# A change to a kernel

A Trainium2 kernel in raw Bass. Each change is traced through the code before it is run; then its result is given, and at the end why.

## The inputs

The reference program's inputs, by name, type and shape:

~~~text
x: float32 [4, 256, 256]
ctx_768: float32 [4, 4096, 192]
L0_xattn_Wq: float32 [256, 1024]
L0_xattn_Wk: float32 [192, 1024]
L0_xattn_Wv: float32 [192, 1024]
L0_xattn_Wo: float32 [1024, 256]
L0_xattn_bo: float32 [256]
L0_attn_q_w: float32 [256, 256]
L0_attn_k_w: float32 [256, 256]
L0_attn_v_w: float32 [256, 256]
L0_attn_Wq: float32 [16, 16, 16]
L0_attn_Wk: float32 [16, 16, 16]
L0_attn_g_w: float32 [256, 256]
L0_attn_g_b: float32 [256]
L0_attn_base_decay_logits: float32 [16, 16]
L0_attn_out_w: float32 [256, 256]
L0_attn_out_b: float32 [256]
L0_attn_ln_g: float32 [256]
L0_attn_ln_b: float32 [256]
L0_ffn_gate_w: float32 [8, 256]
L0_ffn_w1: float32 [8, 256, 256]
L0_ffn_b1: float32 [8, 256]
L0_ffn_w2: float32 [8, 256, 256]
L0_ffn_b2: float32 [8, 256]
L0_ffn_w3: float32 [8, 256, 256]
L0_ffn_b3: float32 [8, 256]
L0_ffn_sw1: float32 [512, 256]
L0_ffn_sw2: float32 [512, 256]
L0_ffn_sw3: float32 [256, 512]
~~~

## The kernel

This version passes the check below. Parts that the changes do not touch are left out, as marked.

~~~python
import concourse.bass as bass
from concourse import mybir
from contextlib import ExitStack
F32 = mybir.dt.float32
F32R = mybir.dt.float32r
ALU = mybir.AluOpType
ACT = mybir.ActivationFunctionType
AX = mybir.AxisListType
P = 128
DM = 256
ROWS = 256
RT = ROWS // P
KEYS = 4096
CTX = 192
HEADS = 16
DH = 64
CH = 512
NC = KEYS // CH
KT = CH // P
QH = 4
NG = HEADS // QH
EPS = 1e-5
MROW = 64
M2 = 96
def cross_attention(nc, nb, top, d):
    ctx = ExitStack()
    with ctx:
        def sb(name, shape, dt=F32):
            return ctx.enter_context(nc.sbuf_tensor(name, shape, dt))
        def sem(name):
            return ctx.enter_context(nc.semaphore(name))
        x1, ident, ones = top["x1"], top["ident"], top["ones"]
        NR = nb * RT
        C = sb("C", [P, 3, KEYS], F32R)
        craw = sb("craw", [P, 2, CH])
        KH = sb("KH", [P, 2, NC, CH], F32R)
        KL = sb("KL", [P, 2, NC, CH], F32R)
        V = sb("V", [P, NC * KT, QH * DH])
        PR = sb("PR", [P, 2, KT * ROWS])
# ... lines 40 to 44 left out
        Q1 = sb("Q1", [P, 2, 2, ROWS], F32R)
        Q2 = sb("Q2", [P, 2, 2, ROWS], F32R)
# ... lines 47 to 49 left out
        nmx = sb("nmx", [P, 2, RT])
# ... lines 51 to 65 left out
        ps = ctx.enter_context(nc.psum_tensor("ps1", [P, 8, 512], F32))
        psS, psK, psA, psO, psV, psM = ps[:, 0:2, :], ps[:, 2, :], ps[:, 3:5, :], ps[:, 5, :], ps[:, 6, :], ps[:, 7, :]
        x_in, c_in, wraw_in = sem("x_in"), sem("c_in"), sem("wraw_in")
        whi, wlo, wst, xst, xn_in = sem("whi"), sem("wlo"), sem("wst"), sem("xst"), sem("xn_in")
# ... lines 70 to 73 left out
        wq_in = [sem(f"wq_in{i}") for i in range(2)]
        wo_in = [sem(f"wo_in{i}") for i in range(2)]
        wv_in = sem("wv_in")
        k_ps, k_hi, k_lo = sem("k_ps"), sem("k_hi"), sem("k_lo")
        a_ps, a_max = sem("a_ps"), sem("a_max")
        s_ps, p_ready, pv_done = sem("s_ps"), sem("p_ready"), sem("pv_done")
        acc_done, fold_done = sem("acc_done"), sem("fold_done")
        o_sb = sem("o_sb")
        l_ps, rl_ready, out_ps, x_added = sem("l_ps"), sem("rl_ready"), sem("out_ps"), sem("x_added")
        q_ps, q_sb, q_hi, q_ready = sem("q_ps"), sem("q_sb"), sem("q_hi"), sem("q_ready")
        m_ready, m_ps, m_row = sem("m_ready"), sem("m_ps"), sem("m_row")
        v_ps, v_sb = sem("v_ps"), sem("v_sb")
        ln = norm_sems(sem, "n1")
        HS = 2 * 2 * NC
        V_JOB = {}
# ... lines 89 to 91 left out
        V_FIRST = sum(late for _, late in V_JOB.values())
        def loops(eng, quad):
            with eng.Fori(0, nb) as b:
                with eng.Fori(0, NG - 1) as g:
                    quad(b * NG + g, b, g, False)
                quad(b * NG + (NG - 1), b, NG - 1, True)
        block = ctx.enter_context(nc.Block())
        @block.sync
        def _(sp):
            def load_ctx(b, c, buf):
                sp.dma_start(crawb[buf], d["ctx"][bass.ds(b, 1), c].rearrange("o p t n -> p (o t) n")).then_inc(craw_in[buf], 16)
            def load_wk(p, slot):
                sp.dma_start(wk[:, slot, :, :].bitcast(F32), d["wk_split"][bass.ds(p, 1)].rearrange("o p t m -> p (o t) m")).then_inc(wk_in[slot], 16)
            def load_wq(p, slot):
                sp.dma_start(wq[:, slot, :, :], d["wq"][bass.ds(p, 1)].rearrange("o p t m -> p (o t) m")).then_inc(wq_in[slot], 16)
            def load_wo(p, slot):
                sp.dma_start(wo[:, slot, :, :], d["wo"][bass.ds(p, 1)].rearrange("o p h m -> p (o h) m")).then_inc(wo_in[slot], 16)
            def load_wv(g):
                sp.dma_start(wv[:].bitcast(F32), d["wv_split"][bass.ds(g, 1)].rearrange("o p t m -> p (o t) m")).then_inc(wv_in, 16)
            def load_xnT(b):
                sp.dma_start(xnT[:], d["xnT"][bass.ds(b, 1)].rearrange("o p t n -> p (o t) n")).then_inc(xn_in, 16)
            sp.dma_start(xin, d["x"]).then_inc(x_in, 16)
            sp.dma_start(rawk, d["wk"]).then_inc(wraw_in, 16)
            load_ctx(0, 0, 0)
            load_ctx(0, 1, 1)
            sp.dma_start(ident[:], d["ident"]).then_inc(c_in, 16)
            sp.dma_start(bo[:], d["bo"]).then_inc(c_in, 16)
            for p in range(2):
# ... lines 120 to 133 left out
            for b in range(nb):
                sp.dma_start(d["xnT"][b], xnT_all[:, :, b * ROWS:b * ROWS + ROWS]).then_inc(xst, 16)
            sp.wait_ge(xst, 16 * nb)
            load_xnT(0)
            load_wo(NC - 1, 1)
            load_wo(0, 0)
            for c in range(2, NC):
                sp.wait_ge(cready, c - 1)
                load_ctx(0, c, c % 2)
            def quad(it, b, g, last):
                for pi in range(2):
                    p = it * 2 + pi
                    of_next = lambda k: (g * 2 + pi + k) % (HEADS // 2)
                    sp.wait_ge(k_ps, NC * p + NC)
                    load_wk(of_next(2), pi)
                    sp.wait_ge(q_ps, p + 1)
                    load_wq(of_next(2), pi)
                    if pi == 1:
                        sp.wait_ge(v_ps, it * 16 + 16)
                        load_wv((g + 1) % NG)
                    if last and pi == 0:
                        sp.wait_ge(q_ps, p + 2)
                        load_xnT((b + 1) % nb)
                        for c in range(NC):
                            sp.wait_ge(cready, b * NC + NC + c)
                            load_ctx((b + 1) % nb, c, 0)
                    sp.wait_ge(out_ps, 2 * p + 3)
                    load_wo(of_next(1), (pi + 1) % 2)
            loops(sp, quad)
        @block.tensor
        def _(pe):
            bank = lambda r: ps[:, r % 4, :]
            pe.wait_ge(c_in, 32)
            transpose_rows(pe, ln, NR, lambda r: x1[:, RT + r, :], bank, ident)
            pe.wait_ge(ln["t_sb"], NR)
            def split_product(out, stationary, moving):
                for i, (w, c) in enumerate([(0, 0), (0, 1), (2, 0), (1, 2), (3, 2)]):
                    mm = pe.matmul(out, stationary(w, c), moving(w, c), start=(i == 0), stop=(i == 4))
                return mm
            def project_q(slot):
                for t in range(2):
                    mm = pe.matmul(psM[:, 0:ROWS], wq[:, slot, t, :], xnT[:, t, :], start=(t == 0), stop=(t == 1))
                mm.then_inc(q_ps, 1)
            def project_k(slot, c):
                split_product(psK, lambda w, _: wk[:, slot, w, :], lambda _, k: C[:, k, c * CH:c * CH + CH]).then_inc(k_ps, 1)
            def guess(slot, h, c):
                for t in range(RT):
                    pe.matmul(psA[:, t, :], Q1[:, slot, h, t * P:t * P + P], KH[:, h, c, :],
                              start=True, stop=True).then_inc(a_ps, 1)
            def project_v(u):
                for k in range(2):
                    t = 2 * u + k
                    mm = split_product(psV[:, k * 256:k * 256 + 256], lambda _, c: C[:, c, t * P:t * P + P],
                                       lambda w, _: wv[:, w, :])
                mm.then_inc(v_ps, 1)
            def scores(slot, h, c):
                for k in range(KT):
                    out = psS[:, k // 2, (k % 2) * ROWS:(k % 2) * ROWS + ROWS]
                    pe.matmul(out, KH[:, h, c, k * P:k * P + P], Q1[:, slot, h, :], start=True, stop=False)
                    mm = pe.matmul(out, KL[0:M2, h, c, k * P:k * P + P], Q2[0:M2, slot, h, :], start=False, stop=True)
                mm.then_inc(s_ps, 1)
            def weighted_sum(hd, h, c):
                for k in range(KT):
                    half = k % 2
                    mm = pe.matmul(psO[half * DH:half * DH + DH, h * ROWS:h * ROWS + ROWS], V[:, c * KT + k, hd * DH:hd * DH + DH],
                                   PR[:, h, k * ROWS:k * ROWS + ROWS],
                                   start=(c == 0 and k < 2 and h == 0), stop=(c == NC - 1 and k >= 2), skip_group_check=True)
                mm.then_inc(pv_done, 1)
            def row_sums():
                for h in range(2):
                    for t in range(RT):
                        mm = pe.matmul(psM[:, 2 * h + t:2 * h + t + 1], accf[:, h, t * P:t * P + P], ones[:, 0:1], start=True, stop=True)
                mm.then_inc(l_ps, 1)
            def project_out(slot, h):
                for t in range(RT):
                    mm = pe.matmul(psM[:, t * DM:t * DM + DM], Ot[:, h, t * P:t * P + P], wo[:, slot, h, :], start=True, stop=True)
                mm.then_inc(out_ps, 1)
            def max_row(h):
                for t in range(RT):
                    mm = pe.matmul(psM[MROW:MROW + 1, h * ROWS + t * P:h * ROWS + t * P + P], nmx[:, h, t:t + 1], ident[:, :],
                                   start=True, stop=True)
                mm.then_inc(m_ps, 1)
            pe.wait_ge(xn_in, 16)
            pe.wait_ge(wq_in[0], 16)
            project_q(0)
            pe.wait_ge(wk_in[0], 16)
            for c in range(NC):
                pe.wait_ge(cready, c + 1)
                if c > 0:
                    pe.wait_ge(k_lo, 2 * c)
                    pe.wait_ge(k_hi, 4 * c)
                project_k(0, c)
                for u in range(2 * c, min(2 * c + 2, V_FIRST)):
                    if u == 0:
                        pe.wait_ge(wv_in, 16)
                        pe.wait_ge(wlo, 2)
                    else:
                        pe.wait_ge(v_sb, u)
                    project_v(u)
                if c > 0:
                    if c == 1:
                        pe.wait_ge(q_ready, 1)
                    for h in range(2):
                        pe.wait_ge(k_hi, 4 * (c - 1) + 2 * h + 2)
                        if 2 * (c - 1) + h > 0:
                            pe.wait_ge(a_max, 4 * (c - 1) + 2 * h)
                        guess(0, h, c - 1)
            pe.wait_ge(init, 5)
            pe.sem_inc(pv_done, 1)
            pe.sem_inc(out_ps, 1)
            pe.sem_inc(m_ps, 1)
            for half in range(2):
                pe.matmul(psO[half * DH:half * DH + DH, :], V[:, 31, DH:2 * DH], PR[:, 1, 0:2 * ROWS],
                          start=True, stop=False, skip_group_check=True)
            def quad(it, b, g, last):
                for t in range(HS):
                    pi, c, h = t // (2 * NC), t % (2 * NC) // 2, t % 2
                    p, T = it * 2 + pi, it * HS + t
                    nslot = (pi + 1) % 2
                    chunk = NC * p + c
                    nchunk = chunk + NC
                    def sum_before():
                        pe.wait_ge(p_ready, T + 1)
                        u = (t - 1) % HS
                        if t > 0 and pi == 0:
                            pe.wait_ge(v_sb, it * 16 + 2 * (u % (2 * NC) // 2) + 2)
                        if t % (2 * NC) == 1:
                            pe.wait_ge(o_sb, p + 1)
                        weighted_sum(u // (2 * NC) * 2 + u % 2, u % 2, u % (2 * NC) // 2)
                    if c == 0 and h == 0:
                        for k in range(2):
                            pe.wait_ge(k_hi, 4 * (NC * p + NC - 1) + 2 * k + 2)
                            pe.wait_ge(a_max, 4 * (NC * p + NC - 1) + 2 * k)
                            guess(pi, k, NC - 1)
                            if k == 0:
                                sum_before()
                        pe.wait_ge(m_ready, 2 * p + 1)
                        pe.wait_ge(x_added, 4 * p + 4)
                        max_row(0)
                    if c == 0:
                        pe.wait_ge(m_row, 2 * p + 1 + h)
                    pe.wait_ge(k_lo, 2 * chunk + h + 1)
                    pe.wait_ge(p_ready, T + 1)
                    scores(pi, h, c)
                    if c == 0 and h == 0:
                        pe.wait_ge(m_ready, 2 * p + 2)
                        max_row(1)
                    if c == 0 and h == 1:
                        pe.wait_ge(wq_in[nslot], (it + 1 + pi) * 16)
                        if last and pi == 1:
                            pe.wait_ge(xn_in, (b + 2) * 16)
                        project_q(nslot)
                    if h == 1:
                        if c > 0:
                            if c == 1:
                                pe.wait_ge(q_ready, p + 2)
                            pe.wait_ge(k_hi, 4 * nchunk)
                            pe.wait_ge(a_max, 4 * (nchunk - 1))
                            guess(nslot, 0, c - 1)
                        if c == 0:
                            pe.wait_ge(wk_in[nslot], (it + 1 + pi) * 16)
                        if last and pi == 1:
                            pe.wait_ge(cready, b * NC + NC + c + 1)
                        pe.wait_ge(k_lo, 2 * nchunk)
                        if c == 0:
                            pe.wait_ge(k_hi, 4 * nchunk)
                        project_k(nslot, c)
                        if c > 0:
                            pe.wait_ge(a_max, 4 * (nchunk - 1) + 2)
                            guess(nslot, 1, c - 1)
                    if not (c == 0 and h == 0):
                        sum_before()
                    if t in V_JOB:
                        u, ahead = V_JOB[t]
                        if u == 0:
                            pe.wait_ge(wv_in, (it + 1) * 16 + 16)
                        pe.wait_ge(v_sb, (it + ahead) * 16 + u)
                        project_v(u)
                    if c == 2 and h == 0:
                        pe.wait_ge(fold_done, 4 * p + 4)
                        pe.wait_ge(q_sb, p + 2)
                        row_sums()
                    if c in (3, 4) and h == 0:
                        pe.wait_ge(rl_ready, p + 1)
                        pe.wait_ge(x_added, 4 * p + 2 * (c - 3) + 4)
                        pe.wait_ge(wo_in[nslot], (it + 1) * 16)
                        project_out(nslot, c - 3)
            loops(pe, quad)
            pairs = nb * HEADS // 2
            pe.wait_ge(p_ready, pairs * 2 * NC + 1)
            weighted_sum(QH - 1, 1, NC - 1)
            pe.wait_ge(fold_done, 4 * pairs + 4)
            pe.wait_ge(q_sb, pairs + 1)
            row_sums()
            pe.wait_ge(rl_ready, pairs + 1)
            pe.wait_ge(wo_in[1], (nb * NG + 1) * 16)
            pe.wait_ge(o_sb, pairs + 1)
            for h in range(2):
                pe.wait_ge(x_added, 4 * pairs + 2 * h + 4)
                project_out(1, h)
        @block.scalar
        def _(act):
            norm_sqrt(act, ln, rs)
            act.wait_ge(wraw_in, 16)
            act.activation(khf[:, 0:2048], rawk, ACT.Copy).then_inc(whi, 1)
            act.dma_start(rawv, d["wv"]).then_inc(wraw_in, 16)
            copy_rows(act, ln, NR, lambda r: ps[:, r % 4, :], xnT_all)
            def context_hi(c, buf):
                act.activation(C[:, 0:3:2, c * CH:c * CH + CH], crawb[buf], ACT.Copy).then_inc(chi, 1)
            def keys_hi(c):
                for h in range(2):
                    for half in range(2):
                        act.activation(KH[half * DH:half * DH + DH, h, c, :], psK[h * DH:h * DH + DH], ACT.Copy).then_inc(k_hi, 1)
            def scale_q():
                act.activation(qs[:], psM[:, 0:ROWS], ACT.Copy, scale=float(DH) ** -0.5).then_inc(q_sb, 1)
            def copy_max(slot, h):
                act.activation(Q2[MROW:MROW + 1, slot, h, :], psM[MROW:MROW + 1, h * ROWS:h * ROWS + ROWS], ACT.Copy).then_inc(m_row, 1)
            for c in range(2):
                act.wait_ge(craw_in[c], 16)
                context_hi(c, c)
            act.wait_ge(wraw_in, 32)
            act.activation(klf[:, 0:2048], rawv, ACT.Copy).then_inc(whi, 1)
            act.wait_ge(q_ps, 1)
            scale_q()
            act.wait_ge(wst, 128)
            for c in range(NC):
# ... lines 360 to 362 left out
                act.wait_ge(k_ps, c + 1)
                keys_hi(c)
            act.wait_ge(init, 5)
            act.sem_inc(p_ready, 1)
            def quad(it, b, g, last):
                for t in range(HS):
                    pi, c, h = t // (2 * NC), t % (2 * NC) // 2, t % 2
                    p, T = it * 2 + pi, it * HS + t
                    if c == 0 and h == 0:
                        act.wait_ge(pv_done, T + 2)
                        act.wait_ge(out_ps, 2 * p + 1)
                        act.activation(flat(Ot[:, :, :]), psO, ACT.Copy).then_inc(o_sb, 1)
                        act.wait_ge(m_ps, 2 * p + 2)
                        copy_max(pi, 0)
                    act.wait_ge(s_ps, T + 1)
                    act.wait_ge(pv_done, T + 1)
                    act.wait_ge(acc_done, T + 1)
                    act.activation(PR[:, h, :], flat(psS), ACT.Exp).then_inc(p_ready, 1)
                    if c == 0 and h == 0:
                        act.wait_ge(m_ps, 2 * p + 3)
                        copy_max(pi, 1)
                    if c == 0 and h == 1:
                        act.wait_ge(q_ps, p + 2)
                        act.wait_ge(q_ready, p + 1)
                        scale_q()
                    if h == 1:
                        act.wait_ge(k_ps, NC * (p + 1) + c + 1)
                        keys_hi(c)
                    if last and 4 <= t < 4 + 2 * NC and h == 0:
                        k = (t - 4) // 2
                        act.wait_ge(craw_in[0], 64 + (b * NC + k + 1) * 16)
                        act.wait_ge(k_ps, NC * (it * 2 + 1) + k + 1)
                        context_hi(k, 0)
            loops(act, quad)
            pairs = nb * HEADS // 2
            act.wait_ge(pv_done, pairs * 2 * NC + 2)
            act.wait_ge(out_ps, 2 * pairs + 1)
            act.activation(flat(Ot[:, :, :]), psO, ACT.Copy).then_inc(o_sb, 1)
        @block.vector
        def _(dve):
            def context_lo(c, buf):
                k = slice(c * CH, c * CH + CH)
                dve.tensor_tensor(C[:, 1, k], crawb[buf][:, 0, :], C[:, 0, k].bitcast(F32), ALU.subtract)
                dve.tensor_tensor(C[DH:, 2, k], crawb[buf][DH:, 1, :], C[DH:, 2, k].bitcast(F32), ALU.subtract).then_inc(cready, 1)
            def keys_lo(c, h):
                dve.tensor_tensor(KL[0:DH, h, c, :], psK[h * DH:h * DH + DH], KH[h * DH:h * DH + DH, h, c, :].bitcast(F32), ALU.subtract).then_inc(k_lo, 1)
            def chunk_max(h, c, t):
                dve.tensor_reduce(amx[:, h, t, c:c + 1], psA[:, t, :], AX.X, ALU.max).then_inc(a_max, 1)
            def negate_max(h):
                dve.tensor_reduce(nmx[:, h, :], amx[:, h, :, :], AX.X, ALU.max, negate=True).then_inc(m_ready, 1)
            def copy_v(u):
                dve.tensor_copy(flat(V[:, 2 * u:2 * u + 2, :]), psV).then_inc(v_sb, 1)
            def split_q(slot, before):
                dve.tensor_copy(qh[:], qs[:]).then_inc(q_hi, 1)
                dve.wait_ge(q_hi, before + 1)
                for h in range(2):
                    own = slice(h * DH, h * DH + DH)
                    dve.tensor_copy(Q1[0:DH, slot, h, :], qh[own, :].bitcast(F32))
                    dve.tensor_copy(Q2[0:DH, slot, h, :], qh[own, :].bitcast(F32))
                    ins = dve.tensor_tensor(Q1[DH:, slot, h, :], qs[own, :], qh[own, :].bitcast(F32), ALU.subtract)
                ins.then_inc(q_ready, 1)
            dve.memset(ones[:], 1.0)
            dve.memset(zero[:], 0.0)
            dve.memset(accf[:, :, :], 1.0)
            dve.memset(Q2[MROW:M2].bitcast(F32), 0.0).then_inc(init, 1)
            dve.wait_ge(x_in, 16)
            norm_vector(dve, ln, NR, lambda r: xin[:, r, :], lambda r: x1[:, RT + r, :], st6, mv, rs)
            dve.wait_ge(whi, 1)
            dve.tensor_tensor(khf[:, 2048:4096], rawk, khf[:, 0:2048].bitcast(F32), ALU.subtract).then_inc(wlo, 1)
# ... lines 432 to 437 left out
            dve.wait_ge(c_in, 32)
            dve.tensor_tensor(x1[:, RT:, :], xin, bo[:, :].unsqueeze(1).to_broadcast([P, NR, DM]), ALU.add).then_inc(init, 1)
            dve.memset(x1[:, 0:RT, :], 0.0)
            dve.wait_ge(init, 2)
            dve.memset(PR[:, 1, :], 0.0).then_inc(init, 1)
            dve.wait_ge(q_sb, 1)
            split_q(0, 0)
            dve.wait_ge(wst, 128)
            dve.memset(KL[MROW:M2].bitcast(F32), 0.0).then_inc(init, 1)
            dve.wait_ge(init, 4)
            dve.memset(KL[MROW:MROW + 1].bitcast(F32), 1.0)
            dve.wait_ge(xst, 16 * nb)
            dve.memset(V[:, 28:32, :], 0.0).then_inc(init, 1)
            for c in range(NC):
# ... lines 452 to 457 left out
                for h in range(2):
                    if c > 0:
                        for t in range(RT):
                            dve.wait_ge(a_ps, 4 * (c - 1) + 2 * h + t + 1)
                            chunk_max(h, c - 1, t)
                    if c < NC - 1:
                        dve.wait_ge(k_hi, 4 * c + 2 * h + 2)
                        keys_lo(c, h)
            def quad(it, b, g, last):
                for t in range(HS):
                    pi, c, h = t // (2 * NC), t % (2 * NC) // 2, t % 2
                    p = it * 2 + pi
                    nchunk = NC * (p + 1) + c
                    if c == 0 and h == 0:
                        for k in range(2):
                            for r in range(RT):
                                dve.wait_ge(a_ps, 4 * (NC * p + NC - 1) + 2 * k + r + 1)
                                chunk_max(k, NC - 1, r)
                            dve.wait_ge(a_max, 4 * (NC * p + NC - 1) + 2 * k + 2)
                            dve.wait_ge(m_ps, 2 * p + 1)
                            negate_max(k)
                        for k in range(2):
                            dve.wait_ge(k_hi, 4 * (NC * p + NC - 1) + 2 * k + 2)
                            keys_lo(NC - 1, k)
                    if c == 0 and h == 1:
                        dve.wait_ge(q_sb, p + 2)
                        split_q((pi + 1) % 2, p + 1)
                    if h == 1:
                        if c > 0:
                            for k in range(2):
                                if c == 1:
                                    dve.wait_ge(m_ready, 2 * p + 2)
                                for r in range(RT):
                                    dve.wait_ge(a_ps, 4 * (nchunk - 1) + 2 * k + r + 1)
                                    chunk_max(k, c - 1, r)
                                if k == 0 and c < NC - 1:
                                    for j in range(2):
                                        dve.wait_ge(k_hi, 4 * nchunk + 2 * j + 2)
                                        keys_lo(c, j)
                        else:
                            for j in range(2):
                                dve.wait_ge(k_hi, 4 * nchunk + 2 * j + 2)
                                keys_lo(c, j)
                    if t in V_JOB:
                        u, ahead = V_JOB[t]
                        dve.wait_ge(v_ps, (it + ahead) * 16 + u + 1)
                        copy_v(u)
                    if c == 2 and h == 0:
                        dve.wait_ge(l_ps, p + 1)
                        dve.wait_ge(x_added, 4 * p + 4)
                        dve.reciprocal(rl[:, :], psM[:, 0:2 * RT]).then_inc(rl_ready, 1)
                    if c in (3, 4) and h == 0:
                        k = c - 3
                        dve.wait_ge(rl_ready, p + 1)
                        dve.wait_ge(out_ps, 2 * p + k + 2)
                        dve.wait_ge(x_added, 4 * p + 2 * k + 4)
                        add_rows((p + NC - 1) // NC, k)
                    if last and 4 <= t < 4 + 2 * NC and h == 0:
                        k = (t - 4) // 2
                        dve.wait_ge(chi, b * NC + NC + k + 1)
                        context_lo(k, 0)
            def add_rows(slot, h):
                for t in range(RT):
                    row = x1[:, bass.ds(slot * RT + t, 1), :].rearrange("p o n -> p (o n)")
                    dve.scalar_tensor_tensor(out=row, in0=psM[:, t * DM:t * DM + DM], scalar=rl[:, 2 * h + t:2 * h + t + 1], in1=row,
                                             op0=ALU.mult, op1=ALU.add).then_inc(x_added, 1)
            dve.sem_inc(x_added, 4)
            loops(dve, quad)
            pairs = nb * HEADS // 2
            dve.wait_ge(l_ps, pairs + 1)
            dve.wait_ge(x_added, 4 * pairs + 4)
            dve.reciprocal(rl[:, :], psM[:, 0:2 * RT]).then_inc(rl_ready, 1)
            dve.wait_ge(rl_ready, pairs + 1)
            for h in range(2):
                dve.wait_ge(out_ps, 2 * pairs + h + 2)
                dve.wait_ge(x_added, 4 * pairs + 2 * h + 4)
                add_rows(nb, h)
            dve.wait_ge(x_added, 4 * pairs + 8)
        @block.gpsimd
        def _(pool):
            pool.wait_ge(init, 5)
            pool.sem_inc(acc_done, 2)
            pool.sem_inc(fold_done, 4)
            def quad(it, b, g, last):
                for t in range(HS):
                    pi, c, h = t // (2 * NC), t % (2 * NC) // 2, t % 2
                    p, T = it * 2 + pi, it * HS + t
                    pool.wait_ge(p_ready, T + 2)
                    if c == 0:
                        pool.wait_ge(fold_done, 4 * p + 2 * h + 2)
                        pool.tensor_tensor(acc[:, h, :], PR[:, h, :], zero[:, 0:1].to_broadcast([P, KT * ROWS]), ALU.add).then_inc(acc_done, 1)
                    else:
                        pool.wait_ge(acc_done, T + 1)
                        pool.tensor_tensor(acc[:, h, :], acc[:, h, :], PR[:, h, :], ALU.add).then_inc(acc_done, 1)
# ... lines 552 to 558 left out
def norm_sems(sem, name):
    return {k: sem(f"{name}_{k}") for k in ("stats", "mean", "var", "sqrt", "rstd", "normed", "t_ps", "t_sb")}
def norm_vector(dve, s, tiles, src, dst, st6, mv, rs, ready=None):
    for r in range(tiles):
        if ready:
# ... lines 564 to 568 left out
    dve.wait_ge(s["mean"], tiles)
    dve.tensor_scalar(rs[:], mv[:, :, 1], EPS, None, ALU.add).then_inc(s["var"], 1)
    dve.wait_ge(s["sqrt"], 1)
    dve.reciprocal(rs[:], rs[:]).then_inc(s["rstd"], 1)
# ... lines 573 to 575 left out
def norm_sqrt(act, s, rs):
    act.wait_ge(s["var"], 1)
    act.activation(rs[:], rs[:], ACT.Sqrt).then_inc(s["sqrt"], 1)
def transpose_rows(pe, s, tiles, src, bank, ident):
    for r in range(tiles):
        pe.wait_ge(s["normed"], r + 1)
        if r >= 4:
            pe.wait_ge(s["t_sb"], r - 3)
        for t in range(2):
            mm = pe.transpose(bank(r)[:, t * P:t * P + P], src(r)[:, t * P:t * P + P], ident[:, :])
        mm.then_inc(s["t_ps"], 1)
def copy_rows(act, s, tiles, bank, dst):
    for r in range(tiles):
        act.wait_ge(s["t_ps"], r + 1)
        act.activation(dst[:, :, r * P:r * P + P], bank(r)[:, 0:2 * P].rearrange("p (t n) -> p t n", t=2), ACT.Copy).then_inc(s["t_sb"], 1)
def recurrence(nc, nb, top, d):
    x1, ident = top["x1"], top["ident"]
    NR = nb * RT
    N = nb * ROWS
    HALVES = max(1, N // 512)
    W = N // HALVES
    G = 2
    ctx = ExitStack()
    with ctx:
        def sb(name, shape, dt=F32):
            return ctx.enter_context(nc.sbuf_tensor(name, shape, dt))
        def sem(name):
            return ctx.enter_context(nc.semaphore(name))
# ... lines 604 to 627 left out
        M = sb("M", [P, 2, N])
# ... lines 629 to 632 left out
        ps = ctx.enter_context(nc.psum_tensor("ps2", [P, 8, 512], F32))
# ... lines 634 to 643 left out
        NJ = len(pairs)
# ... lines 645 to 647 left out
        def _(sp):
            sp.dma_start(w6[:], d["w6"]).then_inc(w_in[0], 16)
            sp.dma_start(rope[:], d["rope"][:, :, 0:W]).then_inc(w_in[1], 16)
            sp.dma_start(gb[:], d["gb"]).then_inc(w_in[1], 16)
            sp.dma_start(dl[:], d["dl"]).then_inc(w_in[1], 16)
            sp.dma_start(seq[:], d["seq"][:, 0:N]).then_inc(w_in[1], 16)
            sp.dma_start(bd[:], d["bd"]).then_inc(w_in[1], 16)
            sp.dma_start(selv[:], d["selv"]).then_inc(w_in[2], 16)
            sp.dma_start(sely[:], d["sely"]).then_inc(w_in[2], 16)
            sp.dma_start(ow[:], d["ow"]).then_inc(w_in[3], 16)
            sp.dma_start(vecs[:], d["vecs"]).then_inc(w_in[3], 16)
        bank = lambda r: ps[:, 4 + r % 4, :]
        @block.tensor
        def _(pe):
# ... lines 662 to 665 left out
            def project(i, g, hf, out):
                for t in range(2):
                    mm = pe.matmul(out, w6[:, i, t, g * P:g * P + P], uT[:, t, cols(hf)], start=(t == 0), stop=(t == 1))
                return mm
            for n, (g, hf) in enumerate(pairs):
# ... lines 671 to 681 left out
                for i in range(2):
                    pe.wait_ge(rot_ready, 2 * n + i + 1)
                    if n:
                        pe.wait_ge([qr_ready, kk_ready][i], n)
                    pe.matmul(ps[:, 6 + i, 0:W], bd[:, i, g, :], rot[:, i, :], start=True, stop=True).then_inc(r_ps, 1)
            pe.wait_ge(qr_ready, NJ)
            pe.wait_ge(kk_ready, NJ)
            pe.wait_ge(vlo, NJ)
            pe.wait_ge(selr, 1)
            def broadcast_v(j, g, dd):
                for hf in range(HALVES):
                    out = ps[:, 2 * (j % 2) + hf, 0:W]
                    pe.matmul(out, selvr[:, dd, :], vh[:, g, cols(hf)], start=True, stop=False)
                    mm = pe.matmul(out, selvr[:, dd, :], vl[:, g, cols(hf)], start=False, stop=True)
                mm.then_inc(v_ps, 1)
            def sum_r(j, g, dd):
                k, e = dd // 4, dd % 4
                for hf in range(HALVES):
                    mm = pe.matmul(ps[32 * k:32 * k + 32, 4 + 2 * g + hf, 0:W], sely[:, e, :], qm[:, j % 2, cols(hf)],
                                   start=(e == 0), stop=(e == 3), skip_group_check=True)
                mm.then_inc(y_ps, 1)
# ... lines 703 to 722 left out
        def _(act):
# ... lines 724 to 727 left out
            act.wait_ge(w_in[2], 32)
            act.activation(selvr[:, :, :], selv[:, :, :], ACT.Copy).then_inc(selr, 1)
            for n, (g, hf) in enumerate(pairs):
                act.wait_ge(pr_ps, 4 * n + 3)
# ... lines 732 to 734 left out
                act.wait_ge(pr_ps, 4 * n + 4)
                act.activation(vh[:, g, cols(hf)], ps[:, 4, 0:W], ACT.Copy).then_inc(vhi, 1)
                act.wait_ge(r_ps, 2 * n + 1)
                act.activation(qr[:, g, cols(hf)], ps[:, 6, 0:W], ACT.Copy).then_inc(qr_ready, 1)
            for g in range(G):
                act.wait_ge(y_ps, 16 * g + 16)
                act.activation(yT[:, g, :].rearrange("p (a n) -> p a n", a=HALVES), ps[:, 4 + 2 * g:4 + 2 * g + HALVES, 0:W], ACT.Copy).then_inc(y_sb, 1)
            norm_sqrt(act, lo, rsc)
        @block.vector
        def _(dve):
# ... lines 745 to 747 left out
            for g in range(G):
                dve.tensor_scalar(dect[:, g, :], seq[:, :], dec[:, g:g + 1], None, ALU.mult).then_inc(dect_ready, 1)
            for n, (g, hf) in enumerate(pairs):
                for i in range(2):
# ... lines 752 to 783 left out
            dve.wait_ge(fin, 1)
            dve.tensor_tensor(x1[:, RT:, :], u[:, :, :], x1[:, RT:, :], ALU.add).then_inc(fin, 1)
            dve.wait_ge(fin, 2)
        @block.gpsimd
        def _(pool):
# ... lines 789 to 800 left out
            pool.tensor_tensor(u[:, :, :], u[:, :, :], vecs[:, 0, :].unsqueeze(1).to_broadcast([P, NR, DM]), ALU.add).then_inc(ub, 1)
            pool.tensor_tensor(x1[:, RT:, :], x1[:, RT:, :], vecs[:, 2, :].unsqueeze(1).to_broadcast([P, NR, DM]), ALU.add).then_inc(fin, 1)
def experts(nc, nb, top, d, out):
    x2, ident = top["x1"], top["ident"]
    NR = nb * RT
    N = nb * ROWS
    HALVES = max(1, N // 512)
    W = N // HALVES
    E = 8
    ctx = ExitStack()
    with ctx:
        def sb(name, shape, dt=F32):
            return ctx.enter_context(nc.sbuf_tensor(name, shape, dt))
        def sem(name):
            return ctx.enter_context(nc.semaphore(name))
# ... lines 816 to 840 left out
        ps = ctx.enter_context(nc.psum_tensor("ps3", [P, 8, 512], F32))
# ... lines 842 to 850 left out
        bank = lambda r: ps[:, 4 + r % 4, :]
        jobs = [(m, hf) for m in range(2) for hf in range(HALVES)]
        NJ = len(jobs)
# ... lines 854 to 867 left out
            def load_bc(slot, e):
                for k in range(2):
                    sp.dma_start(bc[:, slot, k, :], d["wm_rows"][bass.ds(e + k * E, 1), 0:N].to_broadcast([P, N])).then_inc(bc_in[slot], 16)
# ... lines 871 to 882 left out
        def _(pe):
# ... lines 884 to 903 left out
            for r in range(NR):
                if r >= 2:
                    pe.wait_ge(wm_sb, r - 1)
                pe.transpose(ps[0:2 * E, 6 + r % 2, 0:P], wm[:, r, :], ident[:, :]).then_inc(wm_ps, 1)
            pe.wait_ge(z_ready, 4 * HALVES)
            pe.wait_ge(wm_sb, NR)
            def layer(slot, a, src, m, hf, out):
                for t in range(2):
                    mm = pe.matmul(out, we[:, slot, a, t, m * P:m * P + P], src[:, t, cols(hf)], start=(t == 0), stop=(t == 1))
                return mm
            def expert(e, slot, first):
                pe.wait_ge(e_in[slot], first)
                base = e * NJ
                for n, (m, hf) in enumerate(jobs):
                    pe.wait_ge(t1_ready, base + n + 1)
                    layer(slot, 0, wT, m, hf, ps[:, n % 2, 0:W]).then_inc(h_ps, 1)
                    pe.wait_ge(t3_ready, base + n + 1)
                    layer(slot, 2, wT, m, hf, ps[:, 2 + n % 2, 0:W]).then_inc(x3_ps, 1)
                pe.wait_ge(h_ready, base + 2 * NJ)
                for n, (m, hf) in enumerate(jobs):
                    pe.wait_ge(xy_ready, base + n + 1)
                    layer(slot, 1, hT, m, hf, ps[:, 4 + n, 0:W]).then_inc(x2_ps, 1)
# ... lines 926 to 939 left out
        def _(act):
# ... lines 941 to 952 left out
            for r in range(NR):
                act.wait_ge(wm_ps, r + 1)
                act.activation(wmT[:, r * P:r * P + P], ps[0:2 * E, 6 + r % 2, 0:P], ACT.Copy).then_inc(wm_sb, 1)
            act.sem_inc(h_ready, NJ)
            def expert(e, k, loads):
                act.wait_ge(e_in[k], loads)
                for n, (m, hf) in enumerate(jobs):
                    act.wait_ge(t1_ready, e * NJ + n + 3)
                    act.wait_ge(x2_ps, e * NJ + 1)
                    act.activation(hT[:, m, cols(hf)], t1[:, m, cols(hf)], ACT.Silu, bias=be[:, k, 0, m:m + 1]).then_inc(h_ready, 1)
# ... lines 963 to 966 left out
        def _(dve):
            norm_vector(dve, ln, NR, lambda r: x2[:, RT + r, :], lambda r: w[:, r, :], st6, mv, rs)
            count = [0]
            def link(ins):
                count[0] += 1
                ins.then_inc(chain, 1)
                dve.wait_ge(chain, count[0])
# ... lines 974 to 1029 left out
            for r in range(NR):
                dve.wait_ge(f_ps, r + 1)
                dve.tensor_tensor(w[:, r, :], ps[:, r % 4, 0:DM], x2[:, RT + r, :], ALU.add).then_inc(added, 1)
                dve.wait_ge(added, r + 1)
                dve.tensor_tensor(w[:, r, :], w[:, r, :], ps[:, 4 + r % 4, 0:DM], ALU.add).then_inc(f_ready, 1)
        @block.gpsimd
        def _(pool):
            pool.wait_ge(t1_ready, 1)
            pool.sem_inc(y_ready, NJ)
            with pool.Fori(0, E) as e:
                for n, (m, hf) in enumerate(jobs):
                    pool.wait_ge(xy_ready, e * NJ + NJ + n + 1)
                    pool.wait_ge(y_ready, e * NJ + n + 1)
                    pool.tensor_tensor(yT[:, m, cols(hf)], yT[:, m, cols(hf)], t3m[:, m, cols(hf)], ALU.add).then_inc(y_ready, 1)
def build(nc, nb, d, x1_out):
    top_ctx = ExitStack()
    with top_ctx:
        def sb(name, shape, dt=F32):
            return top_ctx.enter_context(nc.sbuf_tensor(name, shape, dt))
        x1 = sb("x1", [P, (nb + 1) * RT, DM])
        top = dict(x1=x1, ident=sb("ident_sb", [P, P]), ones=sb("ones_sb", [P, 1]))
        cross_attention(nc, nb, top, d)
        recurrence(nc, nb, top, d)
        experts(nc, nb, top, d, x1_out)
NB = 4
SCRATCH = {"xnT": (NB, P, 2, ROWS), "wk_split": (HEADS // 2, P, 4, P), "wv_split": (NG, P, 4, QH * DH), "wm_rows": (16, NB * ROWS)}
def layout(I, nb):
    import numpy as np
    A = {}
# ... lines 1059 to 1081 left out
    A["rope"] = np.stack([np.tile(cos[dd // 2], (1, 2)), np.tile(sin[dd // 2], (1, 2)) * np.where(dd % 2, 1, -1).astype(f)[:, None]], 1)
# ... lines 1083 to 1106 left out
def kernel(**inputs):
    import numpy as np
    from concourse import bacc
    from concourse.bass_utils import run_bass_kernel_spmd
    arrays = layout({n: np.asarray(a) for n, a in inputs.items()}, NB)
    nc = bacc.Bacc("TRN2", target_bir_lowering=False, num_devices=1)
    d = {n: nc.dram_tensor("in_" + n, a.shape, F32, kind="ExternalInput").ap() for n, a in arrays.items()}
    d |= {n: nc.dram_tensor(n, shape, F32).ap() for n, shape in SCRATCH.items()}
    out = nc.dram_tensor("out_0", (P, NB * RT, DM), F32, kind="ExternalOutput").ap()
    build(nc, NB, d, out)
    r = run_bass_kernel_spmd(nc, [{"in_" + n: a for n, a in arrays.items()}], core_ids=[0])
    return np.ascontiguousarray(r.results[0]["out_0"].transpose(1, 0, 2).reshape(NB, ROWS, DM))
~~~

## The check

Each version is built for the chip and then run in the instruction-level simulator with its race detector on. The run must end, and the outputs must be finite and agree with the reference within bounds. A version can fail by a data race, a semaphore race, a deadlock, NaN or inf, wrong values, a read of memory that it has not written, or a refusal by the build. The simulator fills memory that was never written with NaN and refuses most reads of bytes that still belong to an earlier tile.

## Change 1, to the kernel above

~~~diff
--- before.py
+++ after.py
@@ -176,8 +176,10 @@
                 mm.then_inc(q_ps, 1)
             def project_k(slot, c):
                 split_product(psK, lambda w, _: wk[:, slot, w, :], lambda _, k: C[:, k, c * CH:c * CH + CH]).then_inc(k_ps, 1)
-            def guess(slot, h, c):
+            def guess(slot, h, c, before):
                 for t in range(RT):
+                    if before is not None:
+                        pe.wait_ge(a_max, before + t - 1)
                     pe.matmul(psA[:, t, :], Q1[:, slot, h, t * P:t * P + P], KH[:, h, c, :],
                               start=True, stop=True).then_inc(a_ps, 1)
             def project_v(u):
@@ -186,11 +188,22 @@
                     mm = split_product(psV[:, k * 256:k * 256 + 256], lambda _, c: C[:, c, t * P:t * P + P],
                                        lambda w, _: wv[:, w, :])
                 mm.then_inc(v_ps, 1)
+            def scores_part(part, slot, h, c, k, start=True):
+                out = psS[:, k // 2, (k % 2) * ROWS:(k % 2) * ROWS + ROWS]
+                if part == 0:
+                    return pe.matmul(out, KH[:, h, c, k * P:k * P + P], Q1[:, slot, h, :], start=start, stop=False, skip_group_check=True)
+                return pe.matmul(out, KL[0:M2, h, c, k * P:k * P + P], Q2[0:M2, slot, h, :], start=False, stop=True, skip_group_check=True)
             def scores(slot, h, c):
                 for k in range(KT):
-                    out = psS[:, k // 2, (k % 2) * ROWS:(k % 2) * ROWS + ROWS]
-                    pe.matmul(out, KH[:, h, c, k * P:k * P + P], Q1[:, slot, h, :], start=True, stop=False)
-                    mm = pe.matmul(out, KL[0:M2, h, c, k * P:k * P + P], Q2[0:M2, slot, h, :], start=False, stop=True)
+                    scores_part(0, slot, h, c, k)
+                    mm = scores_part(1, slot, h, c, k)
+                mm.then_inc(s_ps, 1)
+            def scores_without_max(slot, h):
+                for k in range(KT):
+                    scores_part(0, slot, h, 0, k, start=(k % 2 == 0))
+            def scores_with_max(slot, h):
+                for k in range(KT):
+                    mm = scores_part(1, slot, h, 0, k)
                 mm.then_inc(s_ps, 1)
             def weighted_sum(hd, h, c):
                 for k in range(KT):
@@ -210,7 +223,7 @@
                 mm.then_inc(out_ps, 1)
             def max_row(h):
                 for t in range(RT):
-                    mm = pe.matmul(psM[MROW:MROW + 1, h * ROWS + t * P:h * ROWS + t * P + P], nmx[:, h, t:t + 1], ident[:, :],
+                    mm = pe.matmul(psM[MROW:MROW + 1, ROWS + t * P:ROWS + t * P + P], nmx[:, h, t:t + 1], ident[:, :],
                                    start=True, stop=True)
                 mm.then_inc(m_ps, 1)
             pe.wait_ge(xn_in, 16)
@@ -235,9 +248,7 @@
                         pe.wait_ge(q_ready, 1)
                     for h in range(2):
                         pe.wait_ge(k_hi, 4 * (c - 1) + 2 * h + 2)
-                        if 2 * (c - 1) + h > 0:
-                            pe.wait_ge(a_max, 4 * (c - 1) + 2 * h)
-                        guess(0, h, c - 1)
+                        guess(0, h, c - 1, 4 * (c - 1) + 2 * h if 2 * (c - 1) + h > 0 else None)
             pe.wait_ge(init, 5)
             pe.sem_inc(pv_done, 1)
             pe.sem_inc(out_ps, 1)
@@ -260,55 +271,63 @@
                         if t % (2 * NC) == 1:
                             pe.wait_ge(o_sb, p + 1)
                         weighted_sum(u // (2 * NC) * 2 + u % 2, u % 2, u % (2 * NC) // 2)
-                    if c == 0 and h == 0:
-                        for k in range(2):
-                            pe.wait_ge(k_hi, 4 * (NC * p + NC - 1) + 2 * k + 2)
-                            pe.wait_ge(a_max, 4 * (NC * p + NC - 1) + 2 * k)
-                            guess(pi, k, NC - 1)
-                            if k == 0:
-                                sum_before()
-                        pe.wait_ge(m_ready, 2 * p + 1)
-                        pe.wait_ge(x_added, 4 * p + 4)
-                        max_row(0)
-                    if c == 0:
-                        pe.wait_ge(m_row, 2 * p + 1 + h)
-                    pe.wait_ge(k_lo, 2 * chunk + h + 1)
-                    pe.wait_ge(p_ready, T + 1)
-                    scores(pi, h, c)
-                    if c == 0 and h == 0:
-                        pe.wait_ge(m_ready, 2 * p + 2)
-                        max_row(1)
-                    if c == 0 and h == 1:
-                        pe.wait_ge(wq_in[nslot], (it + 1 + pi) * 16)
-                        if last and pi == 1:
-                            pe.wait_ge(xn_in, (b + 2) * 16)
-                        project_q(nslot)
-                    if h == 1:
-                        if c > 0:
-                            if c == 1:
-                                pe.wait_ge(q_ready, p + 2)
-                            pe.wait_ge(k_hi, 4 * nchunk)
-                            pe.wait_ge(a_max, 4 * (nchunk - 1))
-                            guess(nslot, 0, c - 1)
+                    def next_keys():
                         if c == 0:
                             pe.wait_ge(wk_in[nslot], (it + 1 + pi) * 16)
                         if last and pi == 1:
                             pe.wait_ge(cready, b * NC + NC + c + 1)
                         pe.wait_ge(k_lo, 2 * nchunk)
-                        if c == 0:
-                            pe.wait_ge(k_hi, 4 * nchunk)
                         project_k(nslot, c)
-                        if c > 0:
-                            pe.wait_ge(a_max, 4 * (nchunk - 1) + 2)
-                            guess(nslot, 1, c - 1)
-                    if not (c == 0 and h == 0):
-                        sum_before()
-                    if t in V_JOB:
+                    def next_guess(slot, k, n, c):
+                        pe.wait_ge(k_hi, 4 * n + 2 * k + 2)
+                        guess(slot, k, c, 4 * n + 2 * k)
+                    def v_job():
                         u, ahead = V_JOB[t]
                         if u == 0:
                             pe.wait_ge(wv_in, (it + 1) * 16 + 16)
                         pe.wait_ge(v_sb, (it + ahead) * 16 + u)
                         project_v(u)
+                    if c == 0 and h == 0:
+                        next_guess(pi, 0, nchunk - 1, NC - 1)
+                        pe.wait_ge(wq_in[nslot], (it + 1 + pi) * 16)
+                        if last and pi == 1:
+                            pe.wait_ge(xn_in, (b + 2) * 16)
+                        pe.wait_ge(x_added, 4 * p + 4)
+                        project_q(nslot)
+                        sum_before()
+                        next_guess(pi, 1, nchunk - 1, NC - 1)
+                        pe.wait_ge(p_ready, T + 1)
+                        scores_without_max(pi, 0)
+                        pe.wait_ge(m_ready, 2 * p + 1)
+                        max_row(0)
+                        if t in V_JOB:
+                            v_job()
+                        pe.wait_ge(m_row, 2 * p + 1)
+                        scores_with_max(pi, 0)
+                    elif c == 0:
+                        next_keys()
+                        pe.wait_ge(m_ready, 2 * p + 2)
+                        max_row(1)
+                        pe.wait_ge(p_ready, T + 1)
+                        scores_without_max(pi, 1)
+                        pe.wait_ge(m_row, 2 * p + 2)
+                        scores_with_max(pi, 1)
+                        sum_before()
+                    else:
+                        pe.wait_ge(k_lo, 2 * chunk + h + 1)
+                        pe.wait_ge(p_ready, T + 1)
+                        scores(pi, h, c)
+                        if h == 0:
+                            if c == 1:
+                                pe.wait_ge(q_ready, p + 2)
+                            next_guess(nslot, 0, nchunk - 1, c - 1)
+                            sum_before()
+                            next_guess(nslot, 1, nchunk - 1, c - 1)
+                        else:
+                            next_keys()
+                            sum_before()
+                    if t in V_JOB and not (c == 0 and h == 0):
+                        v_job()
                     if c == 2 and h == 0:
                         pe.wait_ge(fold_done, 4 * p + 4)
                         pe.wait_ge(q_sb, p + 2)
@@ -347,7 +366,7 @@
             def scale_q():
                 act.activation(qs[:], psM[:, 0:ROWS], ACT.Copy, scale=float(DH) ** -0.5).then_inc(q_sb, 1)
             def copy_max(slot, h):
-                act.activation(Q2[MROW:MROW + 1, slot, h, :], psM[MROW:MROW + 1, h * ROWS:h * ROWS + ROWS], ACT.Copy).then_inc(m_row, 1)
+                act.activation(Q2[MROW:MROW + 1, slot, h, :], psM[MROW:MROW + 1, ROWS:2 * ROWS], ACT.Copy).then_inc(m_row, 1)
             for c in range(2):
                 act.wait_ge(craw_in[c], 16)
                 context_hi(c, c)
@@ -369,11 +388,14 @@
                     pi, c, h = t // (2 * NC), t % (2 * NC) // 2, t % 2
                     p, T = it * 2 + pi, it * HS + t
                     if c == 0 and h == 0:
+                        act.wait_ge(q_ps, p + 2)
+                        act.wait_ge(q_ready, p + 1)
+                        scale_q()
+                        act.wait_ge(m_ps, 2 * p + 2)
+                        copy_max(pi, 0)
                         act.wait_ge(pv_done, T + 2)
                         act.wait_ge(out_ps, 2 * p + 1)
                         act.activation(flat(Ot[:, :, :]), psO, ACT.Copy).then_inc(o_sb, 1)
-                        act.wait_ge(m_ps, 2 * p + 2)
-                        copy_max(pi, 0)
                     act.wait_ge(s_ps, T + 1)
                     act.wait_ge(pv_done, T + 1)
                     act.wait_ge(acc_done, T + 1)
@@ -381,10 +403,6 @@
                     if c == 0 and h == 0:
                         act.wait_ge(m_ps, 2 * p + 3)
                         copy_max(pi, 1)
-                    if c == 0 and h == 1:
-                        act.wait_ge(q_ps, p + 2)
-                        act.wait_ge(q_ready, p + 1)
-                        scale_q()
                     if h == 1:
                         act.wait_ge(k_ps, NC * (p + 1) + c + 1)
                         keys_hi(c)
@@ -468,33 +486,27 @@
                     pi, c, h = t // (2 * NC), t % (2 * NC) // 2, t % 2
                     p = it * 2 + pi
                     nchunk = NC * (p + 1) + c
-                    if c == 0 and h == 0:
+                    if h == 0:
+                        n = nchunk - 1
                         for k in range(2):
+                            if c == 1:
+                                dve.wait_ge(m_ready, 2 * p + 2)
                             for r in range(RT):
-                                dve.wait_ge(a_ps, 4 * (NC * p + NC - 1) + 2 * k + r + 1)
-                                chunk_max(k, NC - 1, r)
-                            dve.wait_ge(a_max, 4 * (NC * p + NC - 1) + 2 * k + 2)
-                            dve.wait_ge(m_ps, 2 * p + 1)
-                            negate_max(k)
-                        for k in range(2):
-                            dve.wait_ge(k_hi, 4 * (NC * p + NC - 1) + 2 * k + 2)
-                            keys_lo(NC - 1, k)
-                    if c == 0 and h == 1:
-                        dve.wait_ge(q_sb, p + 2)
-                        split_q((pi + 1) % 2, p + 1)
-                    if h == 1:
-                        if c > 0:
-                            for k in range(2):
-                                if c == 1:
-                                    dve.wait_ge(m_ready, 2 * p + 2)
-                                for r in range(RT):
-                                    dve.wait_ge(a_ps, 4 * (nchunk - 1) + 2 * k + r + 1)
-                                    chunk_max(k, c - 1, r)
-                                if k == 0 and c < NC - 1:
+                                dve.wait_ge(a_ps, 4 * n + 2 * k + r + 1)
+                                chunk_max(k, (c - 1) % NC, r)
+                            if c == 0:
+                                dve.wait_ge(a_max, 4 * n + 2 * k + 2)
+                                dve.wait_ge(m_ps, 2 * p + 1)
+                                negate_max(k)
+                                if k == 0:
                                     for j in range(2):
-                                        dve.wait_ge(k_hi, 4 * nchunk + 2 * j + 2)
-                                        keys_lo(c, j)
-                        else:
+                                        dve.wait_ge(k_hi, 4 * n + 2 * j + 2)
+                                        keys_lo(NC - 1, j)
+                    else:
+                        if c == 0:
+                            dve.wait_ge(q_sb, p + 2)
+                            split_q((pi + 1) % 2, p + 1)
+                        if c < NC - 1:
                             for j in range(2):
                                 dve.wait_ge(k_hi, 4 * nchunk + 2 * j + 2)
                                 keys_lo(c, j)
~~~

### Trace

1. The diff by hunk.
- `guess` takes `before` and waits `a_max >= before + t - 1` per tile (psA, banks 3 and 4).
- `scores` is split into `scores_part`, `scores_without_max` and `scores_with_max` (psS, banks 0 and 1, start flags).
- `max_row` writes `psM[64, 256:512]` for both heads (bank 7).
- The prologue `guess` gets the new argument.
- PE `quad`: `project_q` moves to (c0,h0), before `max_row(0)`. Guesses move to h==0. `next_keys` drops the `k_hi` waits. At c==0 the `k_lo` wait before the scores is gone. `v_job` moves at (0,0).
- `copy_max` reads `psM[64, 256:512]`.
- ACT: `scale_q` and `copy_max(pi, 0)` move ahead of the `Ot` copy, and the old `scale_q` block goes.
- DVE: `chunk_max` moves to h==0, and `keys_lo(NC-1)` comes after `negate_max(0)`.

2. Per-tile `a_max` wait. `chunk_max` increments once per (h, t). For n=7, k=0, `before` is 28. Tile t=0 waits 27, which is the read of bank 3 by (chunk 6, h1, t0). Tile t=1 waits 28, the read of bank 4. Each bank is free when it is rewritten. In the prologue, c=1, h=1 gives before=2 and waits 1 and 2, which is also right. In a middle trip (p=0, c=3), n=10 gives before 40 and waits 39 and 40. `chunk_max` for n waits `a_ps >= 4n+2k+r+1`, which matches the PE count, because guesses still come in order n=7, 8, ….

3. psS flags. In `scores_without_max`, k=0 starts bank 0 and clears its bits, then writes columns 0:256. k=1 has start=False and writes columns 256:512, where the bits are clear, so it overwrites. k=2 and k=3 do the same in bank 1. Part 1 then adds onto set bits on all 128 partitions. The Trainium skill, "PSUM — Partial Sum Buffer", names this idiom as valid: `first_mm` only on the first matmul in the bank, with disjoint columns. `pe.wait_ge(p_ready, T + 1)` precedes the writes in both branches, so the previous Exp has finished reading psS.

4. Dropped `k_hi` waits before `project_k`. The write to psK needs both `keys_hi` and `keys_lo` of chunk nchunk-1 to be done. `pe.wait_ge(k_lo, 2 * nchunk)` remains. The `keys_lo` for j=1 waits `k_hi >= 4n+4`, so all four ACT reads lie behind it. For p=0, c=0, the wait is 16: fourteen increments come from the prologue and two from `keys_lo(7, j)`. The order is closed through DVE.

5. Dropped `k_lo` wait at c==0. At (0,0) the old wait was `2*chunk+1`. The previous pair's `next_keys` at c=1 waited `2*(chunk+1)`, which covers it. For p=0 the prologue waited `k_lo >= 2c` at c=1. At (0,1), `next_keys` waits a larger value. `keys_lo(NC-1, j)` overwrites KL chunk 7 after `a_ps` of guesses issued behind the last `scores` of pair p-1. The skill page cited in step 3 states that matmuls complete in program order, so those reads are finished.

6. Deadlock search at (0,0), p=0.
- PE `project_q` gives q_ps=2. ACT waits q_ps 2 and q_ready 1, both available, and runs `scale_q`.
- `max_row(0)` needs m_ready 1, which comes from `negate_max(0)` after guess k=0. It gives m_ps=2, and ACT `copy_max` gives m_row=1.
- The `Ot` copy needs pv_done T+2=2, which comes from `sum_before` earlier in the step.
- At (0,1), `next_keys` waits k_lo 16, available as in step 4. `max_row(1)` waits m_ready 2, from DVE. It gives m_ps=3, and ACT `copy_max(pi, 1)` follows the Exp of step 0. `sum_before` waits o_sb 1, given at (0,0).
- At c=1, h=0, `q_ready >= 2` comes from `split_q` at DVE (0,1), after q_sb 2. `k_hi >= 34` comes from `keys_hi(0)` at ACT (0,1).
- SP reloads `wq` after `q_ps >= p+1` and `xnT` after `q_ps >= p+2`. Neither depends on PE progress past the point where the data is needed.
No cycle appears among the printed waits.

7. `max_row(1)` against `copy_max(pi, 0)`. Both heads now use `psM[64, 256:512]`. `pe.wait_ge(m_row, 2 * p + 1)` at (0,0) precedes `max_row(1)`, so head 0's row has been copied. `max_row(0)` of pair p follows `m_row >= 2p` from the previous pair. `project_q` follows `x_added >= 4p+4`, which covers the `add_rows` reads of psM.

8. `max_row(0)` against `scale_q`. `project_q(nslot)` writes `psM[:, 0:256]`, and ACT `scale_q` reads `psM[:, 0:ROWS]` on all 128 partitions after `q_ps >= p+2`. `max_row(0)` then writes `psM[64, 256:512]`, which is the same bank 7, quadrant 2 (partitions 64 to 95). Does anything order this write after the ACT read?
- The PE waits between the two are `p_ready >= T+1`, `k_hi >= 4n+4`, `a_max >= 4n+1` and `4n+2`, and `m_ready >= 2p+1`. With T=0, n=7: p_ready 1 is the prologue `sem_inc`, and k_hi 32 is the prologue `keys_hi(7)`. Both come before `scale_q` in ACT's stream.
- `a_max` and `m_ready` come from DVE, whose waits at (0,0) in the block that issues `chunk_max` and `negate_max` are `a_ps`, `a_max`, `m_ps` and `k_hi >= 32`. None of them reaches `scale_q`. DVE's `q_sb >= p+2` comes only at (0,1).
- PE's `q_sb >= p+2` is at c==2, too late.
- In the other direction, ACT waits `m_ps >= 2p+2` only after `scale_q`.
- For p=1 (T=16), p_ready 17 is the Exp of step 15 and k_hi 64 is `keys_hi(7)` of step 15. Both again come before `scale_q`.
In the passing version `project_q` came after both `max_row` calls and after `m_row >= 2p+2`, so the pair was ordered. The columns are disjoint, but the Trainium skill, "PSUM — Partial Sum Buffer", says that two engines on one bank and quadrant collide whether or not the bytes differ, and that the guard must be by bank and quadrant. A PE write and an ACT read of bank 7, quadrant 2 are therefore unordered at every (0,0) step, first at p=0.

9. Remaining places. `max_row(1)` is ordered after `scale_q` through m_row, since `copy_max(pi, 0)` follows it on ACT. `start=True` in `max_row` clears bits only, and the `project_q` group is already complete, so the q values survive. `negate_max(1)` waits only `m_ps >= 2p+1`, but it writes `nmx[:, 1]` while `max_row(0)` reads `nmx[:, 0]`. `scale_q` overwrites `qs` after `q_ready >= p+1`. The contents of `V_JOB` are left out. No new buffer is allocated and no operand changes its engine.

10. Forecast. Counts, accumulation flags and liveness hold on the printed lines. The fault found is step 8: `max_row(0)` writes bank 7 with no semaphore chain from `scale_q`'s read of that bank and quadrant. In time the read probably ends first, and the bytes are disjoint, so values would come out right. A pass remains possible if only overlapping bytes are flagged. The missing order exists on every schedule, though, and a PSUM bank conflict counts as a data race, so the run is expected to stop with a data race at the first loop step.

Verdict before the run: it fails with a data race (chance of passing: 30 in 100).

### Result

The version failed with a data race.

~~~text
PsumBankConflict: PSUM bank conflict (core 0): PE WRITE(ps1) and the earlier Activation READ(ps1) both use PSUM bank 7, partitions 64-95, and nothing orders them: the earlier instruction is Activation instruction #54 and engine PE is only synchronized with Activation instructions through #53.
Prior Instruction I-3699 : ACT Activation wait:S[q_ready]>=R[Activation_tmp_3696] out=[dt.float32@qs_set:[[256, 128], [1, 256]]] in=[dt.float32@ps1_set+3584:[[4096, 128], [1, 256]], 0, 0.125, 0] func=ActivationFunctionType.Copy  update:S[q_sb]++1
Current Instruction I-641 :  PE Matmult wait:S[m_ready]>=R[PE_tmp_638] out=[dt.float32@ps1_set+265984:[[4096, 1], [1, 128]]] in=[dt.float32@ident_sb_set:[[128, 128], [1, 128]], dt.float32@nmx_set:[[4, 128], [1, 1]]] start_tensor_calc=True stop_tensor_calc=True tile_size=(128, 32) tile_position=(0, 64) 
~~~

## Trying a fix

Step 8 found this fault: the PE write at ps1 offset 265984 is `max_row(0)`, tile t=0, and Activation #54 is `scale_q`, which increments `q_sb`. The repair needs PE to wait `q_sb >= p + 2` before `max_row(0)`, leaving `project_q` early.

~~~diff
--- before.py
+++ after.py
@@ -300,4 +300,5 @@
                         scores_without_max(pi, 0)
                         pe.wait_ge(m_ready, 2 * p + 1)
+                        pe.wait_ge(q_sb, p + 2)
                         max_row(0)
                         if t in V_JOB:
~~~

The prologue gives `q_sb` 1 and each pair adds one, so p+2 names exactly this pair's `scale_q`. Its own waits, `q_ps >= p+2` and `q_ready >= p+1`, are met by work before `max_row(0)`, so no cycle forms. `max_row(1)` is ordered through `m_row`, and `row_sums` has its own wait. The remaining risk is a second fault in the moved guesses, the split score groups or the hidden `V_JOB` schedule. Chance of passing: 86 in 100.

The patched version passed the check.

The pass confirms that ordering `max_row(0)` after `scale_q` clears the report and that no second fault showed; the patched version was not run on a chip. The wait cures the fault, since `scale_q` itself increments `q_sb`. It gives up only the overlap with `scale_q` of `max_row(0)` and of a `v_job()` issued right behind it; the early `project_q` stays, and the rest of PE's stream already waited for `m_row`, which comes after `scale_q`. The later `q_sb` wait before `row_sums()` in the loop now asks for a count already reached, so it adds no order.

## Why change 1 failed

The rule is in the Trainium skill, "PSUM — Partial Sum Buffer": two engines on one bank and quadrant collide even at disjoint columns. In the original kernel `project_q` was issued after both `max_row` calls, so the `q_ps` wait ordered `scale_q` behind them. By that page an overlap on a chip raises `PSUM_COLLISION` and can corrupt the read; whether the two overlap in time was not run.

The trace in hindsight. Step 8 decided it: it named the pair, the bank and the quadrant, and also p=0, which the message does not print; its counts (p_ready 1 and 17, k_hi 32 and 64) recount correctly. The result settles the doubt of step 10: the check flags bank and quadrant, not only overlapping bytes. The remark that the read "probably ends first" was a guess, not run. Steps 6 and 9 rested in part on left-out lines: the contents of `V_JOB`, which set when `v_job()` runs and the counts it waits for, and parts of the ACT and DVE prologues. The patched version keeps the lines of steps 2 to 7, and the check found no fault there.

To carry over. When a matmul and the ACT or DVE read of its result are moved earlier, list every later PE write to the same PSUM bank and 32-partition quadrant, disjoint columns included, and check that each is ordered after the read: by its own wait or an earlier PE wait, on a semaphore that the read or a later compute instruction or drain of that engine increments, or by a chain of waits through another engine.
